# A change to a kernel

A Trainium2 kernel in raw Bass. Each change is traced through the code before it is run; then its result is given, and at the end why.

## The inputs

The reference program's inputs, by name, type and shape:

~~~text
x: float32 [128, 128, 384]
adj: bool [128, 128, 128]
L0_gnn_W: float32 [12, 384, 32]
L0_gnn_b: float32 [32]
L0_gnn_w_src: float32 [12, 32, 1]
L0_gnn_w_dst: float32 [12, 32, 1]
L0_gnn_H_w: float32 [384, 384]
L0_gnn_H_b: float32 [384]
L1_gnn_Wq: float32 [384, 384]
L1_gnn_bq: float32 [384]
L1_gnn_Wk: float32 [384, 384]
L1_gnn_bk: float32 [384]
L1_gnn_Wv: float32 [384, 384]
L1_gnn_bv: float32 [384]
L1_gnn_Wf: float32 [384, 384]
L1_gnn_bf: float32 [384]
~~~

## The kernel

This version passes the check below. Parts that the changes do not touch are left out, as marked.

~~~python
from contextlib import ExitStack
import concourse.bass as bass
from concourse import mybir
ALU = mybir.AluOpType
ACT = mybir.ActivationFunctionType
AX_X = mybir.AxisListType.X
F32 = mybir.dt.float32
BF16 = mybir.dt.bfloat16
F16 = mybir.dt.float16
I32 = mybir.dt.int32
RMAX = bass.bass_isa.ReduceOp.max
U8 = mybir.dt.uint8
P = 128
UNROLL = 4
EPS = 1e-5
MASKED0 = -999.0
NEG = -9e15
SLOPE = 0.2
PS = 1024.0
HS = 1024.0
W_TOP, V_TOP = 2.0 ** 13, 2.0 ** 5
W_H, W_G, W_Q, W_K, W_V, W_F, V0, V1, M_GB = range(9)
def program(nc, x, adj, W, b, w_src, w_dst, HwT, H_b, Wq, bq, Wk, bk, Wv, bv, Wf, bf, out):
    NB, N, D = x.shape
    E = b.shape[0]
    A = D // E
    HEADS = 6
    DH = D // HEADS
    KC = D // P
    HP = P // DH
    AB = 512 // N
    assert N == P and KC == 3 and A == 12 and E == 32 and HP == 2 and NB % UNROLL == 0
    SCALE = float(DH) ** -0.5
    with ExitStack() as ctx:
# ... lines 35 to 38 left out
        ident = sb("ident", [P, P])
        identb = sb("identb", [P, P], BF16)
# ... lines 41 to 46 left out
        fac = sb("fac", [P, 8])
        qkb = sb("qkb", [P, 2, KC])
        bvr = sb("bvr", [P, D])
        bfr = sb("bfr", [P, D])
        b0r = sb("b0r", [P, E])
        w_ds = sb("w_ds", [P, 2, D])
        sel_d = sb("sel_d", [96, A, P], BF16)
        one_s = sb("one_s", [96, A, P], BF16)
        sel_b = sb("sel_b", [96, P], BF16)
        hb = sb("hb", [96, D])
        hbp = sb("hbp", [96, D], BF16)
        hbr = sb("hbr", [96, D])
        hbm = sb("hbm", [96, D], BF16)
        mhalf = sb("mhalf", [P, 1])
        xin = sb("xin", [P, 4, D])
        adj8 = sb("adj8", [P, 4, N], U8)
        maskb = sb("maskb", [P, 4, N], BF16)
        h0 = sb("h0", [P, 4, D])
        xh = sb("xh", [P, 2, D])
        tg = sb("tg", [P, 2, D])
# ... lines 67 to 69 left out
        h0T = sb("h0T", [P, 2, 2, KC, N], F16)
        th = sb("th", [P, 2, D])
        ths = sb("ths", [P, 2, D])
        hs = sb("hs", [P, 2, A, E])
        hp32 = sb("hp32", [P, 2, A, E])
        hp = sb("hp", [P, 2, 2, A, E + 1], F16)
        sd32 = sb("sd32", [P, 2 * A])
        sdn = sb("sdn", [P, 2, 3, 32], BF16)
        sdp = sb("sdp", [96, 2, N], BF16)
        u2 = sb("u2", [P, 2, A, N])
        lk = sb("lk", [P, 2, A, N])
        p0 = sb("p0", [P, 2, A, N])
        p0T = sb("p0T", [P, 2, 2, A, N], F16)
        mx0 = sb("mx0", [P, 2, A])
        rd0 = sb("rd0", [P, 2, A])
# ... lines 85 to 88 left out
        x1 = sb("x1", [P, 2, D])
        x1b = sb("x1b", [P, 2, D])
        h1 = sb("h1", [P, 2, D])
        h1T = sb("h1T", [P, 2, 2, KC, N], F16)
        qkT = sb("qkT", [P, 2, 2, KC, N])
        vs = sb("vs", [P, 2, D])
        vp32 = sb("vp32", [P, 2, D])
        vp = sb("vp", [P, 2, 2, HEADS, DH + 1], F16)
        p1 = sb("p1", [P, 2, HP, KC, N])
        p1T = sb("p1T", [P, 2, 2, HP, KC, N], F16)
# ... lines 99 to 101 left out
        cx = sb("cx", [P, 2, D])
        cxT = sb("cxT", [P, 2, 2, KC, N], F16)
        outs = sb("outs", [P, 2, D])
        res = sb("res", [P, 2, D])
        bst = [sb(f"bst{i}", [P, 2, 6]) for i in range(2)]
        mv = [sb(f"mv{i}", [P, 2, 2]) for i in range(2)]
        ve = [sb(f"ve{i}", [P, 2, 1]) for i in range(2)]
        rstd = [sb(f"rstd{i}", [P, 2, 1]) for i in range(2)]
        nmr = [sb(f"nmr{i}", [P, 2, 1]) for i in range(2)]
# ... lines 111 to 125 stand in the diff
        setup_pool = sem("setup_pool")
        setup_dve = sem("setup_dve")
        maxima_done = sem("maxima_done")
        maxima_spread = sem("maxima_spread")
        scales_done = sem("scales_done")
        weights_done = sem("weights_done")
        x_loaded = [sem(f"x_loaded{i}") for i in range(4)]
        adj_loaded = [sem(f"adj_loaded{i}") for i in range(4)]
        stored = [sem(f"stored{i}") for i in range(2)]
        names = """bn0_done aggr0_done ve0_done rstd0_done nmr0_done h0_done xh_done mask_done
            h0T_mm h0T_done H_mm th_done hp_done gate_mm tg_done ths_done sd32_done sdhi_done sdr1_done
            sdmid_done sdlo_done sdT_mm sd_done h0Th_done h1Th_done cxTh_done z_mm u2a_done u2_done lka_done lk_done mx0a_done mx0_done p0a_done p0_done
            p0Ta_mm p0T_mm p0Tah_done p0Th_done p0Ta_done p0T_done p1Th_done hph_done hpl_done vh_done vl_done pv0_mm rd0_done feat_done fpos_done fexp_done elu_done eg_done x1_done sg_done hq_done hg_done c0_done
            bn1_done aggr1_done ve1_done rstd1_done nmr1_done h1_done x1b_done h1T_mm h1T_done qk_mm qk_done
            v_mm v_done sc_mm mx1_done mxn_done p1_done p1T_mm p1T_done pv1_mm rd1_done cx_done cxT_mm cxT_done
            out_mm hs_done vs_done outs_done res_done""".split()
        s = {n: sem(n) for n in names}
        def after(eng, name, g):
            if not isinstance(g, int) or 0 <= g < NB:
                eng.wait_ge(s[name], g + 1)
        def steps(eng, body):
# ... lines 147 to 150 left out
            with eng.Fori(2, NB // UNROLL - 1) as turn:
                for j in range(UNROLL):
                    body(turn * UNROLL + j, j, turn, lambda k: True)
# ... lines 154 to 157 left out
        def _(sp):
            def load(g, slot):
                sp.dma_start(xin[:, slot, :], x[g]).then_inc(x_loaded[slot], 16)
                sp.dma_start(adj8[:, slot, :], adj[g]).then_inc(adj_loaded[slot], 16)
            def on_rows(v, rows):
                return v.rearrange("(o n) -> o n", o=1).to_broadcast([rows, v.shape[0]])
            load(0, 0)
            for n, (dst, src) in enumerate([
# ... lines 166 to 170 left out
            def body(t, j, turn, live):
                if live(-2):
                    after(sp, "xh_done", t - 2)
                    after(sp, "mask_done", t - 2)
# ... lines 175 to 178 left out
            steps(sp, lambda t, j, turn, live: None if isinstance(t, int) and t < 0 else body(t, j, turn, live))
# ... lines 180 to 182 left out
        def _(pool):
            for n, m in enumerate((ident, identb, sel_d, one_s, sel_b)):
                nc.gpsimd.memset(m[:], 0.0).then_inc(setup_pool, 1)
            nc.gpsimd.memset(mhalf[:], -0.5).then_inc(setup_pool, 1)
            for m in (hp, vp):
# ... lines 188 to 191 left out
            for m in (ident, identb):
# ... lines 193 to 195 left out
            for r in range(3):
                for m, first in ((sel_d, 0), (one_s, A)):
                    nc.gpsimd.affine_select(out=m[:], in_=m[:], compare_op=ALU.not_equal, fill=1.0,
                                            base=-(32 * r + first), pattern=[[-1, A], [0, P]],
# ... lines 200 to 202 left out
                nc.gpsimd.affine_select(out=sel_b[:], in_=sel_b[:], compare_op=ALU.not_equal, fill=1.0,
                                        base=-32 * r, pattern=[[0, P]], channel_multiplier=1).then_inc(setup_pool, 1)
                count += 1
                pool.wait_ge(setup_pool, count)
            nc.gpsimd.memset(sdn[:], 0.0).then_inc(setup_pool, 1)
            pool.wait_ge(maxima_done, 1)
            nc.gpsimd.partition_all_reduce(wall[:], wmax[:], P, RMAX).then_inc(maxima_spread, 1)
            for n in (9, 10, 13):
# ... lines 211 to 216 stand in the diff
                    after(pool, "h0_done", t)
                    nc.gpsimd.tensor_tensor(xh[:, j % 2, :], xin[:, j, :], h0[:, j, :], ALU.add).then_inc(s["xh_done"], 1)
                if live(1):
                    g, i, k = t - 1, (j - 1) % 2, (j - 1) % 4
                    nc.gpsimd.tensor_scalar(sg[:, i, :], tg[:, i, :], 1.0, 0.5, ALU.add, ALU.mult).then_inc(s["sg_done"], 1)
                    nc.gpsimd.tensor_scalar(hq[:, i, :], h0[:, k, :], 1.0, 1.0, ALU.add, ALU.mult).then_inc(s["hq_done"], 1)
                    after(pool, "sg_done", g)
                    after(pool, "hq_done", g)
                    nc.gpsimd.tensor_tensor(hq[:, i, :], hq[:, i, :], sg[:, i, :], ALU.mult).then_inc(s["hg_done"], 1)
                    after(pool, "hg_done", g)
# ... lines 227 to 253 stand in the diff
                if live(0):
# ... lines 255 to 268 stand in the diff
                    if not isinstance(t, int) or t - 3 >= 2:
# ... lines 270 to 275 stand in the diff
            act.wait_ge(scales_done, 1)
            act.wait_ge(weights_done, 1)
            def body(t, j, turn, live):
                a, b_, c, d = t, t - 1, t - 2, t - 3
                i0, i1 = j % 2, (j + 1) % 2
# ... lines 281 to 297 stand in the diff
                    nc.scalar.activation(th[:, i0, :], ps[:, B_H, 0:D], ACT.Tanh,
                                         scale=inv[:, W_H:W_H + 1]).then_inc(s["th_done"], 1)
# ... lines 300 to 335 stand in the diff
                    after(act, "xh_done", t - 3)
# ... lines 337 to 356 stand in the diff
                    for h in range(HEADS):
                        n, m = h % 2, h // 2
# ... lines 359 to 367 stand in the diff
            count = 0
            def chain(instruction):
                nonlocal count
                count += 1
                instruction.then_inc(setup_dve, 1)
                dve.wait_ge(setup_dve, count)
            ts, tt, stt = nc.vector.tensor_scalar, nc.vector.tensor_tensor, nc.vector.scalar_tensor_tensor
            chain(nc.vector.memset(wmax[:], 0.0))
            for n, (col, src) in enumerate([(m, w32(m).rearrange("p c n -> p (c n)")) for m in range(6)]
                                           + [(M_GB, hb[:]), (V0, b0r[:]), (V1, bvr[:])]):
                dve.wait_ge(w_loaded[n], 16)
                last = nc.vector.tensor_reduce(wmax[0:src.shape[0], col:col + 1], src, AX_X, ALU.max,
                                               apply_absolute_value=True)
            last.then_inc(maxima_done, 1)
            dve.wait_ge(maxima_spread, 1)
            for dst, src in ((V0, W_H), (V1, W_V), (W_G, M_GB), (W_Q, W_K)):
# ... lines 384 to 388 left out
            chain(ts(scl[:, 0:6], scl[:, 0:6], W_TOP, None, ALU.mult))
            chain(ts(scl[:, 6:8], scl[:, 6:8], V_TOP, None, ALU.mult))
            chain(ts(inv[:, 0:6], wall[:, 0:6], 1.0 / (W_TOP * HS), None, ALU.mult))
            chain(ts(inv[:, 6:8], wall[:, 6:8], 1.0 / V_TOP, None, ALU.mult))
            for dst, f, other in ((W_H, inv, scl[:, V0:V0 + 1]), (W_V, inv, scl[:, V1:V1 + 1])):
                chain(tt(fac[:, dst:dst + 1], f[:, dst:dst + 1], other, ALU.mult))
            chain(stt(fac[:, W_F:W_F + 1], inv[:, W_F:W_F + 1], HS, inv[:, V1:V1 + 1], ALU.mult, ALU.mult))
            chain(ts(fac[:, W_G:W_G + 1], inv[:, W_G:W_G + 1], 0.5, None, ALU.mult))
            chain(ts(b0r[:], b0r[:], scl[:, V0:V0 + 1], None, ALU.mult))
            chain(ts(bvr[:], bvr[:], scl[:, V1:V1 + 1], None, ALU.mult))
# ... lines 399 to 401 left out
            chain(ts(hb[:], hb[:], scl[0:96, W_G:W_G + 1], HS, ALU.mult, ALU.mult))
            nc.vector.tensor_copy(hbp[:], hb[:]).then_inc(scales_done, 1)
            dve.wait_ge(scales_done, 1)
            chain(tt(hbr[:], hb[:], hbp[:], ALU.subtract))
            chain(nc.vector.tensor_copy(hbm[64:96], hbr[64:96]))
            chain(nc.vector.tensor_copy(hbp[32:64], hbr[32:64]))
            chain(tt(hbp[64:96], hbr[64:96], hbm[64:96], ALU.subtract))
            for m in range(6):
                chain(ts(whi[:, m], w32(m), scl[:, m:m + 1], None, ALU.mult))
                last = stt(wlo[:, m], w32(m), scl[:, m:m + 1], whi[:, m], ALU.mult, ALU.subtract)
            last.then_inc(weights_done, 1)
            def norm(k, src, g, i, between):
                nc.vector.bn_stats(bst[k][:, i, :], src).then_inc(s[f"bn{k}_done"], 1)
                after(dve, f"bn{k}_done", g)
                between()
                nc.vector.bn_aggr(mv[k][:, i, :], bst[k][:, i, :]).then_inc(s[f"aggr{k}_done"], 1)
                after(dve, f"aggr{k}_done", g)
                nc.vector.tensor_scalar(ve[k][:, i, :], mv[k][:, i, 1:2], EPS, None, ALU.add).then_inc(s[f"ve{k}_done"], 1)
            def norm_bias(k, g, i):
                after(dve, f"rstd{k}_done", g)
                nc.vector.scalar_tensor_tensor(nmr[k][:, i, :], mv[k][:, i, 0:1], -1.0, rstd[k][:, i, :],
                                               ALU.mult, ALU.mult).then_inc(s[f"nmr{k}_done"], 1)
            def low_part(name, low, source, scale, high, g):
                after(dve, f"{name}h_done", g)
                nc.vector.scalar_tensor_tensor(low, source, scale, high, ALU.mult,
                                               ALU.subtract).then_inc(s[f"{name}_done"], 1)
            pv1 = ps[:, B_PV1, 0:HEADS * (DH + 1)].rearrange("p (h e) -> p h e", e=DH + 1)
            def body(t, j, turn, live):
                a, b_, c, d = t, t - 1, t - 2, t - 3
                i0, i1 = j % 2, (j + 1) % 2
                if live(2):
                    pv = ps[:, B_PV0, 0:A * (E + 1)].rearrange("p (a e) -> p a e", e=E + 1)
                    after(dve, "pv0_mm", c)
                    nc.vector.reciprocal(rd0[:, i0, :], pv[:, :, E:E + 1]).then_inc(s["rd0_done"], 1)
                    after(dve, "rd0_done", c)
                    nc.vector.scalar_tensor_tensor(feat[:, i0, :].rearrange("p (a e) -> p a e", e=E), pv[:, :, 0:E],
                                                   inv[:, V0:V0 + 1], rd0[:, i0, :].unsqueeze(2).to_broadcast([P, A, E]),
                                                   ALU.mult, ALU.mult).then_inc(s["feat_done"], 1)
                    after(dve, "feat_done", c)
                    nc.vector.tensor_scalar(fpos[:, i0, :], feat[:, i0, :], 0.0, None, ALU.max).then_inc(s["fpos_done"], 1)
                if live(0):
                    low_part("h0T", h0T[:, i0, 1], bank(B_H0T), HS, h0T[:, i0, 0], a)
                if live(2):
                    after(dve, "fpos_done", c)
                    after(dve, "fexp_done", c)
                    nc.vector.scalar_tensor_tensor(eg[:, i0, :], fexp[:, i0, :], 1.0, fpos[:, i0, :], ALU.min,
                                                   ALU.add).then_inc(s["elu_done"], 1)
                    after(dve, "elu_done", c)
                    after(dve, "c0_done", c)
                    nc.vector.tensor_tensor(eg[:, i0, :], eg[:, i0, :], sg[:, i0, :], ALU.mult).then_inc(s["eg_done"], 1)
                    after(dve, "eg_done", c)
# ... lines 453 to 537 stand in the diff
            mm = nc.tensor.matmul
            pe.wait_ge(setup_pool, 21)
            pe.wait_ge(weights_done, 1)
            def transposes(dst, src):
                for c in range(KC):
                    last = nc.tensor.transpose(dst[:, c, :], src[:, c * P:(c + 1) * P], ident[:])
                return last
            def values_of(dst, pT, v):
                mm(dst, pT[:, 0, :], v[:, 0, :], start=True, stop=False)
                mm(dst, pT[:, 0, :], v[:, 1, :], start=False, stop=False)
                return mm(dst, pT[:, 1, :], v[:, 0, :], start=False, stop=True)
            def project(dst, name, xT, w, g, start=True):
                after(pe, f"{name}h_done", g)
                for c in range(KC):
                    for n, part in enumerate((whi, wlo)):
                        mm(dst, xT[:, 0, c, :], part[:, w, c, :], start=(start and c == 0 and n == 0), stop=False)
                after(pe, f"{name}_done", g)
                for c in range(KC):
                    last = mm(dst, xT[:, 1, c, :], whi[:, w, c, :], start=False, stop=(c == KC - 1))
                return last
# ... lines 558 to 593 stand in the diff
                            for n_, (part, x, k) in enumerate(terms):
                                last = mm(ps[:, B_QK + n, m * N:(m + 1) * N], part[:, w, k, m * P:(m + 1) * P],
# ... lines 596 to 618 stand in the diff
                        mm(bank(B_SC + n), identb[:], mk, start=True, stop=False)
                    for h in range(HEADS):
                        q = slice(DH * (h % 2), DH * (h % 2) + DH)
# ... lines 622 to 642 stand in the diff
                        last = values_of(ps[:, B_PV0, h * (E + 1):(h + 1) * (E + 1)],
                                         p0T[:, i1, :, h, :], hp[:, i1, :, h, :])
# ... lines 645 to 652 stand in the diff
           L1_gnn_Wk, L1_gnn_bk, L1_gnn_Wv, L1_gnn_bv, L1_gnn_Wf, L1_gnn_bf):
    import numpy as np
    import concourse.bacc as bacc
    from concourse import mybir as mb
    from concourse.bass_utils import run_bass_kernel_spmd
# ... lines 658 to 673 left out
    for name, v in arrays.items():
# ... lines 675 to 678 left out
    r = run_bass_kernel_spmd(nc, [{f"in_{k}": v for k, v in arrays.items()}], core_ids=[0])
    return r.results[0]["out_x"]
~~~

## The check

Each version is built for the chip and then run in the instruction-level simulator with its race detector on. The run must end, and the outputs must be finite and agree with the reference within bounds. A version can fail by a data race, a semaphore race, a deadlock, NaN or inf, wrong values, a read of memory that it has not written, or a refusal by the build. The simulator fills memory that was never written with NaN and refuses most reads of bytes that still belong to an earlier tile.

## Change 1, to the kernel above

~~~diff
--- before.py
+++ after.py
@@ -111,15 +111,15 @@
         ps = ctx.enter_context(nc.psum_tensor("ps", [P, 8, 512], F32))
         def bank(i, n=N, k=KC):
             return ps[:, i, 0:k * n].rearrange("p (c n) -> p c n", n=n)
-        B_H0T, B_GATE, B_H, B_SD, B_CTXT, B_OUT, B_PV1, B_PV0, B_H1T, B_V = 4, 4, 6, 3, 4, 0, 5, 5, 3, 7
-        B_P1T, B_QK, B_P0T, B_SC = 0, 1, 4, 0
+        B_H0T, B_GATE, B_H, B_SD, B_CTXT, B_OUT, B_PV1, B_PV0, B_H1T, B_V = 4, 4, 6, 2, 1, 5, 0, 5, 4, 6
+        B_P1T, B_QK, B_P0T, B_SC = 0, 0, (5, 6, 4), 0
         Z_BANKS = (2, 3, 7)
         def w32(m):
             return (u2, p0, lk)[m // 2][:, m % 2, 0:KC * D // N, :].rearrange("p a n -> p (a n)").rearrange(
                 "p (c n) -> p c n", n=D)
         p1T_banks = ps[:, B_P1T:B_P1T + 2, 0:KC * N].rearrange("p b (c n) -> p b c n", n=N)
-        p0T_banks = {"a": ps[:, B_P0T:B_P0T + 2, :].rearrange("p b (c n) -> p (b c) n", n=N),
-                     "": bank(B_P0T + 2, k=AB)}
+        p0T_banks = {"a": ps[:, B_P0T[0]:B_P0T[0] + 2, :].rearrange("p b (c n) -> p (b c) n", n=N),
+                     "": bank(B_P0T[2], k=AB)}
         heads_of = {"a": slice(0, 2 * AB), "": slice(2 * AB, A)}
         sdT_bank = ps[0:96, B_SD, 0:N // 2].bitcast(BF16)
         w_loaded = [sem(f"w_loaded{i}") for i in range(14)]
@@ -211,6 +211,27 @@
                 pool.wait_ge(w_loaded[n], 16)
             pool.wait_ge(scales_done, 1)
             def body(t, j, turn, live):
+                if live(0):
+                    after(pool, "th_done", t)
+                    after(pool, "sd32_done", t - 1)
+                    nc.gpsimd.tensor_tensor(ths[:], th[:, j % 2, :].unsqueeze(1).to_broadcast([P, 2, D]), w_ds[:],
+                                            ALU.mult).then_inc(s["ths_done"], 1)
+                if live(2):
+                    g, i = t - 2, (j - 2) % 2
+                    after(pool, "ve1_done", g)
+                    nc.gpsimd.tensor_tensor(rstd[1][:, i, :], ve[1][:, i, :], mhalf[:], ALU.pow).then_inc(s["rstd1_done"], 1)
+                if live(0):
+                    after(pool, "hs_done", t)
+                    nc.gpsimd.tensor_tensor(hp32[:, j % 2], hs[:, j % 2], b0r[:].unsqueeze(1).to_broadcast([P, A, E]),
+                                            ALU.add).then_inc(s["hp_done"], 1)
+                if live(-1):
+                    g, i, k = t + 1, (j + 1) % 2, (j + 1) % 4
+                    pool.wait_ge(adj_loaded[k], 16 * (turn + (1 if j == 3 else 0)) + 16)
+                    after(pool, "sc_mm", g - 4)
+                    after(pool, "ve0_done", g)
+                    nc.gpsimd.tensor_tensor(rstd[0][:, i, :], ve[0][:, i, :], mhalf[:], ALU.pow).then_inc(s["rstd0_done"], 1)
+                    nc.gpsimd.tensor_scalar(maskb[:, k, :], adj8[:, k, :], -1.0, -NEG, ALU.add,
+                                            ALU.mult).then_inc(s["mask_done"], 1)
                 if live(1):
                     after(pool, "tg_done", t - 1)
                 if live(0):
@@ -227,27 +248,6 @@
                     nc.gpsimd.tensor_tensor(c0[:, i, :], xh[:, i, :], hq[:, i, :], ALU.subtract).then_inc(s["c0_done"], 1)
                 if live(2):
                     g, i = t - 2, (j - 2) % 2
-                    after(pool, "ve1_done", g)
-                    nc.gpsimd.tensor_tensor(rstd[1][:, i, :], ve[1][:, i, :], mhalf[:], ALU.pow).then_inc(s["rstd1_done"], 1)
-                if live(0):
-                    after(pool, "th_done", t)
-                    after(pool, "sd32_done", t - 1)
-                    nc.gpsimd.tensor_tensor(ths[:], th[:, j % 2, :].unsqueeze(1).to_broadcast([P, 2, D]), w_ds[:],
-                                            ALU.mult).then_inc(s["ths_done"], 1)
-                if live(0):
-                    after(pool, "hs_done", t)
-                    nc.gpsimd.tensor_tensor(hp32[:, j % 2], hs[:, j % 2], b0r[:].unsqueeze(1).to_broadcast([P, A, E]),
-                                            ALU.add).then_inc(s["hp_done"], 1)
-                if live(-1):
-                    g, i, k = t + 1, (j + 1) % 2, (j + 1) % 4
-                    pool.wait_ge(adj_loaded[k], 16 * (turn + (1 if j == 3 else 0)) + 16)
-                    after(pool, "sc_mm", g - 4)
-                    after(pool, "ve0_done", g)
-                    nc.gpsimd.tensor_tensor(rstd[0][:, i, :], ve[0][:, i, :], mhalf[:], ALU.pow).then_inc(s["rstd0_done"], 1)
-                    nc.gpsimd.tensor_scalar(maskb[:, k, :], adj8[:, k, :], -1.0, -NEG, ALU.add,
-                                            ALU.mult).then_inc(s["mask_done"], 1)
-                if live(2):
-                    g, i = t - 2, (j - 2) % 2
                     after(pool, "x1_done", g)
                     after(pool, "res_done", g - 2)
                     nc.gpsimd.tensor_tensor(x1b[:, i, :], x1[:, i, :], bfr[:], ALU.add).then_inc(s["x1b_done"], 1)
@@ -255,14 +255,6 @@
                     after(pool, "hph_done", t)
                     nc.gpsimd.tensor_tensor(hp[:, j % 2, 1, :, 0:E], hp32[:, j % 2], hp[:, j % 2, 0, :, 0:E],
                                             ALU.subtract).then_inc(s["hpl_done"], 1)
-                if live(2):
-                    after(pool, "vs_done", t - 2)
-                    nc.gpsimd.tensor_tensor(vp32[:, j % 2, :], vs[:, j % 2, :], bvr[:], ALU.add).then_inc(s["v_done"], 1)
-                if live(2):
-                    after(pool, "vh_done", t - 2)
-                    nc.gpsimd.tensor_tensor(vp[:, j % 2, 1, :, 0:DH], vp32[:, j % 2, :].rearrange("p (h e) -> p h e", e=DH),
-                                            vp[:, j % 2, 0, :, 0:DH],
-                                            ALU.subtract).then_inc(s["vl_done"], 1)
                 if live(3):
                     after(pool, "x1b_done", t - 3)
                     after(pool, "outs_done", t - 3)
@@ -270,6 +262,14 @@
                         pool.wait_ge(stored[(j - 3) % 2], 32 * turn + 16 * ((j - 3) // 2))
                     nc.gpsimd.tensor_tensor(res[:, (j - 3) % 2, :], outs[:, (j - 3) % 2, :], x1b[:, (j - 3) % 2, :],
                                             ALU.add).then_inc(s["res_done"], 1)
+                if live(2):
+                    after(pool, "vs_done", t - 2)
+                    nc.gpsimd.tensor_tensor(vp32[:, j % 2, :], vs[:, j % 2, :], bvr[:], ALU.add).then_inc(s["v_done"], 1)
+                if live(2):
+                    after(pool, "vh_done", t - 2)
+                    nc.gpsimd.tensor_tensor(vp[:, j % 2, 1, :, 0:DH], vp32[:, j % 2, :].rearrange("p (h e) -> p h e", e=DH),
+                                            vp[:, j % 2, 0, :, 0:DH],
+                                            ALU.subtract).then_inc(s["vl_done"], 1)
             steps(pool, body)
         @block.scalar
         def _(act):
@@ -281,17 +281,6 @@
                 if live(2):
                     after(act, "feat_done", c)
                     nc.scalar.activation(fexp[:, i0, :], feat[:, i0, :], ACT.Exp).then_inc(s["fexp_done"], 1)
-                if live(1):
-                    after(act, "z_mm", b_)
-                    after(act, "lk_done", b_ - 2)
-                    after(act, "lka_done", b_ - 2)
-                    nc.scalar.mul(u2[:, i1, 2 * AB:A, :], bank(Z_BANKS[2], k=AB), SLOPE).then_inc(s["u2_done"], 1)
-                    nc.scalar.mul(u2[:, i1, 0:2 * AB, :],
-                                  ps[:, Z_BANKS[0]:Z_BANKS[0] + 2, :].rearrange("p b (c n) -> p (b c) n", n=N),
-                                  SLOPE).then_inc(s["u2a_done"], 1)
-                if live(3):
-                    after(act, "p1T_mm", d)
-                    nc.scalar.mul(p1T[:, i1, 0], p1T_banks, PS).then_inc(s["p1Th_done"], 1)
                 if live(0):
                     after(act, "H_mm", a)
                     after(act, "ths_done", a - 2)
@@ -300,36 +289,54 @@
                 if live(0):
                     nc.scalar.activation(hs[:, i0], ps[:, B_H, 0:D].rearrange("p (a e) -> p a e", e=E), ACT.Identity,
                                          scale=fac[:, W_H:W_H + 1]).then_inc(s["hs_done"], 1)
+                if live(0):
+                    after(act, "gate_mm", a)
+                    after(act, "sg_done", a - 2)
+                    nc.scalar.activation(tg[:, i0, :], ps[:, B_GATE, 0:D], ACT.Tanh,
+                                         scale=fac[:, W_G:W_G + 1]).then_inc(s["tg_done"], 1)
+                if live(3):
+                    after(act, "p1T_mm", d)
+                    nc.scalar.mul(p1T[:, i1, 0], p1T_banks, PS).then_inc(s["p1Th_done"], 1)
+                if live(1):
+                    after(act, "p0T_mm", b_ - 2)
+                    after(act, "mx0_done", b_)
+                    for h in range(2 * AB, A):
+                        last = nc.scalar.activation(p0[:, i1, h, :], lk[:, i1, h, :], ACT.Exp, bias=mx0[:, i1, h:h + 1])
+                    last.then_inc(s["p0_done"], 1)
+                if live(1):
+                    for part, heads in heads_of.items():
+                        after(act, f"p0T{part}_mm", b_)
+                        nc.scalar.mul(p0T[:, i1, 0, heads, :], p0T_banks[part], PS).then_inc(s[f"p0T{part}h_done"], 1)
+                if live(0):
+                    after(act, "sdT_mm", a)
+                    after(act, "z_mm", a - 2)
+                    nc.scalar.copy(sdp[:, i0, :], sdT_bank).then_inc(s["sd_done"], 1)
+                if live(3):
+                    after(act, "cxT_mm", d)
+                    nc.scalar.copy(cxT[:, i1, 0], bank(B_CTXT)).then_inc(s["cxTh_done"], 1)
                 if live(2):
                     after(act, "nmr1_done", c)
                     after(act, "h1T_mm", c - 2)
                     nc.scalar.activation(h1[:, i0, :], x1[:, i0, :], ACT.Relu, bias=nmr[1][:, i0, :],
                                          scale=rstd[1][:, i0, :]).then_inc(s["h1_done"], 1)
                 if live(0):
-                    after(act, "gate_mm", a)
-                    after(act, "sg_done", a - 2)
-                    nc.scalar.activation(tg[:, i0, :], ps[:, B_GATE, 0:D], ACT.Tanh,
-                                         scale=fac[:, W_G:W_G + 1]).then_inc(s["tg_done"], 1)
+                    after(act, "hp_done", a)
+                    nc.scalar.copy(hp[:, i0, 0, :, 0:E], hp32[:, i0]).then_inc(s["hph_done"], 1)
+                if live(3):
+                    after(act, "out_mm", d)
+                    nc.scalar.activation(outs[:, i1, :], ps[:, B_OUT, 0:D], ACT.Identity,
+                                         scale=fac[:, W_F:W_F + 1]).then_inc(s["outs_done"], 1)
+                if live(0):
+                    after(act, "z_mm", a)
+                    after(act, "lk_done", a - 2)
+                    after(act, "lka_done", a - 2)
+                    nc.scalar.mul(u2[:, i0, 2 * AB:A, :], bank(Z_BANKS[2], k=AB), SLOPE).then_inc(s["u2_done"], 1)
+                    nc.scalar.mul(u2[:, i0, 0:2 * AB, :],
+                                  ps[:, Z_BANKS[0]:Z_BANKS[0] + 2, :].rearrange("p b (c n) -> p (b c) n", n=N),
+                                  SLOPE).then_inc(s["u2a_done"], 1)
                 if live(2):
                     after(act, "h1T_mm", c)
                     nc.scalar.mul(h1T[:, i0, 0], bank(B_H1T), HS).then_inc(s["h1Th_done"], 1)
-                if live(0):
-                    after(act, "hp_done", a)
-                    nc.scalar.copy(hp[:, i0, 0, :, 0:E], hp32[:, i0]).then_inc(s["hph_done"], 1)
-                if live(3):
-                    after(act, "cxT_mm", d)
-                    nc.scalar.copy(cxT[:, i1, 0], bank(B_CTXT)).then_inc(s["cxTh_done"], 1)
-                if live(1):
-                    after(act, "p0T_mm", b_ - 2)
-                    for part, heads in heads_of.items():
-                        after(act, f"mx0{part}_done", b_)
-                        for h in range(heads.start, heads.stop):
-                            last = nc.scalar.activation(p0[:, i1, h, :], lk[:, i1, h, :], ACT.Exp, bias=mx0[:, i1, h:h + 1])
-                        last.then_inc(s[f"p0{part}_done"], 1)
-                if live(2):
-                    after(act, "v_mm", c)
-                    nc.scalar.activation(vs[:, i0, :], ps[:, B_V, 0:D], ACT.Identity,
-                                         scale=fac[:, W_V:W_V + 1]).then_inc(s["vs_done"], 1)
                 if live(-1):
                     after(act, "nmr0_done", t + 1)
                     after(act, "hq_done", t - 3)
@@ -337,20 +344,21 @@
                     nc.scalar.activation(h0[:, (j + 1) % 4, :], xin[:, (j + 1) % 4, :], ACT.Relu,
                                          bias=nmr[0][:, i1, :], scale=rstd[0][:, i1, :]).then_inc(s["h0_done"], 1)
                 if live(0):
-                    after(act, "sdT_mm", a)
-                    after(act, "z_mm", a - 2)
-                    nc.scalar.copy(sdp[:, i0, :], sdT_bank).then_inc(s["sd_done"], 1)
-                if live(3):
-                    after(act, "out_mm", d)
-                    nc.scalar.activation(outs[:, i1, :], ps[:, B_OUT, 0:D], ACT.Identity,
-                                         scale=fac[:, W_F:W_F + 1]).then_inc(s["outs_done"], 1)
+                    after(act, "p0T_mm", a - 2)
+                    after(act, "mx0a_done", a)
+                    for h in range(0, 2 * AB):
+                        last = nc.scalar.activation(p0[:, i0, h, :], lk[:, i0, h, :], ACT.Exp, bias=mx0[:, i0, h:h + 1])
+                    last.then_inc(s["p0a_done"], 1)
+                if live(2):
+                    after(act, "v_mm", c)
+                    nc.scalar.activation(vs[:, i0, :], ps[:, B_V, 0:D], ACT.Identity,
+                                         scale=fac[:, W_V:W_V + 1]).then_inc(s["vs_done"], 1)
                 if live(2):
                     after(act, "v_done", c)
                     nc.scalar.copy(vp[:, i0, 0, :, 0:DH], vp32[:, i0, :].rearrange("p (h e) -> p h e", e=DH)).then_inc(s["vh_done"], 1)
-                if live(1):
-                    for part, heads in heads_of.items():
-                        after(act, f"p0T{part}_mm", b_)
-                        nc.scalar.mul(p0T[:, i1, 0, heads, :], p0T_banks[part], PS).then_inc(s[f"p0T{part}h_done"], 1)
+                if live(-1):
+                    after(act, "h0T_mm", t + 1)
+                    nc.scalar.mul(h0T[:, i1, 0], bank(B_H0T), HS).then_inc(s["h0Th_done"], 1)
                 if live(2):
                     after(act, "mxn_done", c)
                     after(act, "p1T_mm", c - 2)
@@ -359,9 +367,6 @@
                         last = nc.scalar.activation(p1[:, i0, n, m, :], bank(B_SC + n)[:, m, :], ACT.Exp,
                                                     bias=mxn[:, i0, n, m:m + 1], scale=SCALE)
                     last.then_inc(s["p1_done"], 1)
-                if live(-1):
-                    after(act, "h0T_mm", t + 1)
-                    nc.scalar.mul(h0T[:, i1, 0], bank(B_H0T), HS).then_inc(s["h0Th_done"], 1)
             steps(act, body)
         @block.vector
         def _(dve):
@@ -453,85 +458,93 @@
                     after(dve, "x1b_done", c - 2)
                     after(dve, "h1_done", c - 2)
                     nc.vector.tensor_tensor(x1[:, i0, :], eg[:, i0, :], c0[:, i0, :], ALU.add).then_inc(s["x1_done"], 1)
-                def leaky_last():
-                    if live(1):
-                        after(dve, "u2_done", b_)
-                        after(dve, "p0_done", b_ - 2)
-                        nc.vector.scalar_tensor_tensor(lk[:, i1, 2 * AB:A, :], bank(Z_BANKS[2], k=AB), MASKED0,
-                                                       u2[:, i1, 2 * AB:A, :], ALU.max, ALU.max).then_inc(s["lk_done"], 1)
-                if live(2):
-                    after(dve, "x1_done", c)
-                    norm(1, x1[:, i0, :], c, i0, leaky_last)
-                else:
-                    leaky_last()
                 if live(3):
                     low_part("p1T", p1T[:, i1, 1], p1T_banks, PS, p1T[:, i1, 0], d)
-                if live(1):
-                    after(dve, "u2a_done", b_)
-                    after(dve, "p0_done", b_ - 2)
-                    nc.vector.scalar_tensor_tensor(
-                        lk[:, i1, 0:2 * AB, :],
-                        ps[:, Z_BANKS[0]:Z_BANKS[0] + 2, :].rearrange("p b (c n) -> p (b c) n", n=N), MASKED0,
-                        u2[:, i1, 0:2 * AB, :], ALU.max, ALU.max).then_inc(s["lka_done"], 1)
-                if live(2):
-                    norm_bias(1, c, i0)
+                if live(0):
+                    after(dve, "ths_done", a)
+                    nc.vector.tensor_reduce(sd32[:], ths[:].rearrange("p k (a e) -> p (k a) e", e=E), AX_X,
+                                            ALU.add).then_inc(s["sd32_done"], 1)
                 if live(3):
                     after(dve, "pv1_mm", d)
                     nc.vector.reciprocal(rd1[:, i1, :], pv1[:, :, DH:DH + 1]).then_inc(s["rd1_done"], 1)
+                if live(0):
+                    after(dve, "sd32_done", a)
+                    after(dve, "sdT_mm", a - 2)
+                    nc.vector.tensor_copy(sdn[:, i0, 0, 0:2 * A], sd32[:]).then_inc(s["sdhi_done"], 1)
+                if live(3):
                     after(dve, "rd1_done", d)
                     nc.vector.tensor_tensor(cx[:, i1, :].rearrange("p (h e) -> p h e", e=DH), pv1[:, :, 0:DH],
                                             rd1[:, i1, :].unsqueeze(2).to_broadcast([P, HEADS, DH]),
                                             ALU.mult).then_inc(s["cx_done"], 1)
+                if live(0):
+                    after(dve, "sdhi_done", a)
+                    nc.vector.tensor_tensor(sd32[:], sd32[:], sdn[:, i0, 0, 0:2 * A], ALU.subtract).then_inc(s["sdr1_done"], 1)
+                if live(2):
+                    after(dve, "x1_done", c)
+                    nc.vector.bn_stats(bst[1][:, i0, :], x1[:, i0, :]).then_inc(s["bn1_done"], 1)
+                if live(0):
+                    after(dve, "sdr1_done", a)
+                    nc.vector.tensor_copy(sdn[:, i0, 1, 0:2 * A], sd32[:]).then_inc(s["sdmid_done"], 1)
+                if live(2):
+                    after(dve, "bn1_done", c)
+                if live(0):
+                    after(dve, "sdmid_done", a)
+                    nc.vector.tensor_tensor(sdn[:, i0, 2, 0:2 * A], sd32[:], sdn[:, i0, 1, 0:2 * A], ALU.subtract).then_inc(s["sdlo_done"], 1)
+                if live(2):
+                    nc.vector.bn_aggr(mv[1][:, i0, :], bst[1][:, i0, :]).then_inc(s["aggr1_done"], 1)
+                    after(dve, "aggr1_done", c)
+                    nc.vector.tensor_scalar(ve[1][:, i0, :], mv[1][:, i0, 1:2], EPS, None, ALU.add).then_inc(s["ve1_done"], 1)
                 if live(1):
-                    after(dve, "lka_done", b_)
-                    nc.vector.tensor_reduce(mx0[:, i1, 0:2 * AB], lk[:, i1, 0:2 * AB, :], AX_X, ALU.max,
-                                            negate=True).then_inc(s["mx0a_done"], 1)
-                if live(2):
-                    low_part("h1T", h1T[:, i0, 1], bank(B_H1T), HS, h1T[:, i0, 0], c)
+                    low_part("p0Ta", p0T[:, i1, 1, heads_of["a"], :], p0T_banks["a"], PS, p0T[:, i1, 0, heads_of["a"], :], b_)
+                if live(2):
+                    norm_bias(1, c, i0)
                 if live(3):
                     low_part("cxT", cxT[:, i1, 1], bank(B_CTXT), 1.0, cxT[:, i1, 0], d)
-                def maximum_last():
+                def last_heads():
                     if live(1):
-                        after(dve, "lk_done", b_)
-                        nc.vector.tensor_reduce(mx0[:, i1, 2 * AB:A], lk[:, i1, 2 * AB:A, :], AX_X, ALU.max,
-                                                negate=True).then_inc(s["mx0_done"], 1)
+                        low_part("p0T", p0T[:, i1, 1, heads_of[""], :], p0T_banks[""], PS, p0T[:, i1, 0, heads_of[""], :], b_)
                 if live(-1):
                     k = (j + 1) % 4
                     dve.wait_ge(x_loaded[k], 16 * (turn + (1 if j == 3 else 0)) + 16)
-                    norm(0, xin[:, k, :], t + 1, i1, maximum_last)
+                    norm(0, xin[:, k, :], t + 1, i1, last_heads)
                 else:
-                    maximum_last()
+                    last_heads()
                 if live(-1):
                     norm_bias(0, t + 1, i1)
-                if live(0):
-                    hi, mid, lo = (sdn[:, i0, r, 0:2 * A] for r in range(3))
-                    after(dve, "ths_done", a)
-                    nc.vector.tensor_reduce(sd32[:], ths[:].rearrange("p k (a e) -> p (k a) e", e=E), AX_X,
-                                            ALU.add).then_inc(s["sd32_done"], 1)
-                    after(dve, "sd32_done", a)
-                    after(dve, "sdT_mm", a - 2)
-                    nc.vector.tensor_copy(hi, sd32[:]).then_inc(s["sdhi_done"], 1)
-                    after(dve, "sdhi_done", a)
-                    nc.vector.tensor_tensor(sd32[:], sd32[:], hi, ALU.subtract).then_inc(s["sdr1_done"], 1)
-                    after(dve, "sdr1_done", a)
-                    nc.vector.tensor_copy(mid, sd32[:]).then_inc(s["sdmid_done"], 1)
-                    after(dve, "sdmid_done", a)
-                    nc.vector.tensor_tensor(lo, sd32[:], mid, ALU.subtract).then_inc(s["sdlo_done"], 1)
+                if live(2):
+                    low_part("h1T", h1T[:, i0, 1], bank(B_H1T), HS, h1T[:, i0, 0], c)
+                if live(0):
+                    after(dve, "u2_done", a)
+                    after(dve, "p0_done", a - 2)
+                    nc.vector.scalar_tensor_tensor(lk[:, i0, 2 * AB:A, :], bank(Z_BANKS[2], k=AB), MASKED0,
+                                                   u2[:, i0, 2 * AB:A, :], ALU.max, ALU.max).then_inc(s["lk_done"], 1)
+                if live(0):
+                    after(dve, "u2a_done", a)
+                    after(dve, "p0_done", a - 2)
+                    nc.vector.scalar_tensor_tensor(
+                        lk[:, i0, 0:2 * AB, :],
+                        ps[:, Z_BANKS[0]:Z_BANKS[0] + 2, :].rearrange("p b (c n) -> p (b c) n", n=N), MASKED0,
+                        u2[:, i0, 0:2 * AB, :], ALU.max, ALU.max).then_inc(s["lka_done"], 1)
                 if live(2):
                     after(dve, "qk_mm", c)
                     nc.vector.scalar_tensor_tensor(qkT[:, i0, :, :, :],
                                                    ps[:, B_QK:B_QK + 2, 0:KC * N].rearrange("p b (c n) -> p b c n", n=N),
                                                    inv[:, W_Q:W_Q + 1], qkb[:].unsqueeze(3).to_broadcast([P, 2, KC, N]),
                                                    ALU.mult, ALU.add).then_inc(s["qk_done"], 1)
+                if live(0):
+                    after(dve, "lka_done", a)
+                    nc.vector.tensor_reduce(mx0[:, i0, 0:2 * AB], lk[:, i0, 0:2 * AB, :], AX_X, ALU.max,
+                                            negate=True).then_inc(s["mx0a_done"], 1)
+                if live(0):
+                    after(dve, "lk_done", a)
+                    nc.vector.tensor_reduce(mx0[:, i0, 2 * AB:A], lk[:, i0, 2 * AB:A, :], AX_X, ALU.max,
+                                            negate=True).then_inc(s["mx0_done"], 1)
                 if live(2):
                     scores = ps[:, B_SC:B_SC + 2, 0:KC * N].rearrange("p b (c n) -> p b c n", n=N)
                     after(dve, "sc_mm", c)
                     nc.vector.tensor_reduce(mx1[:, i0, :, :], scores, AX_X, ALU.max).then_inc(s["mx1_done"], 1)
                     after(dve, "mx1_done", c)
                     nc.vector.tensor_scalar(mxn[:, i0, :, :], mx1[:, i0, :, :], -SCALE, None, ALU.mult).then_inc(s["mxn_done"], 1)
-                if live(1):
-                    for part, heads in heads_of.items():
-                        low_part(f"p0T{part}", p0T[:, i1, 1, heads, :], p0T_banks[part], PS, p0T[:, i1, 0, heads, :], b_)
             steps(dve, body)
         @block.tensor
         def _(pe):
@@ -558,36 +571,64 @@
             def body(t, j, turn, live):
                 a, b_, c, d = t, t - 1, t - 2, t - 3
                 i0, i1 = j % 2, (j + 1) % 2
+                if live(0):
+                    after(pe, "vs_done", t - 3)
+                    project(ps[:, B_H, 0:D], "h0T", h0T[:, i0], W_H, a).then_inc(s["H_mm"], 1)
+                if live(0):
+                    mm(ps[:, B_GATE, 0:D], sel_b[:], hbp[:], start=True, stop=False)
+                    project(ps[:, B_GATE, 0:D], "h0T", h0T[:, i0], W_G, a, start=False).then_inc(s["gate_mm"], 1)
                 if live(3):
                     after(pe, "p1_done", d)
                     for h in range(HEADS):
                         last = nc.tensor.transpose(bank(B_P1T + h % 2)[:, h // 2, :], p1[:, i1, h % 2, h // 2, :], ident[:])
                     last.then_inc(s["p1T_mm"], 1)
-                if live(0):
-                    project(ps[:, B_H, 0:D], "h0T", h0T[:, i0], W_H, a).then_inc(s["H_mm"], 1)
-                if live(0):
-                    mm(ps[:, B_GATE, 0:D], sel_b[:], hbp[:], start=True, stop=False)
-                    project(ps[:, B_GATE, 0:D], "h0T", h0T[:, i0], W_G, a, start=False).then_inc(s["gate_mm"], 1)
+                if live(1):
+                    after(pe, "p0a_done", b_)
+                    after(pe, "feat_done", c)
+                    after(pe, "hs_done", a)
+                    for h in range(A):
+                        if h == 2 * AB:
+                            after(pe, "p0_done", b_)
+                            after(pe, "tg_done", a)
+                        last = nc.tensor.transpose(bank(B_P0T[h // AB], k=AB)[:, h % AB, :], p0[:, i1, h, :], ident[:])
+                        if h == 2 * AB - 1:
+                            last.then_inc(s["p0Ta_mm"], 1)
+                    last.then_inc(s["p0T_mm"], 1)
                 if live(3):
                     after(pe, "p1T_done", d)
                     after(pe, "vl_done", d)
-                    after(pe, "feat_done", c)
                     for h in range(HEADS):
                         last = values_of(ps[:, B_PV1, h * (DH + 1):(h + 1) * (DH + 1)],
                                          p1T[:, i1, :, h % 2, h // 2, :], vp[:, i1, :, h, :])
                     last.then_inc(s["pv1_mm"], 1)
+                if live(0):
+                    after(pe, "sdlo_done", a)
+                    after(pe, "lka_done", t - 1)
+                    nc.tensor.transpose(sdT_bank, sdn[:, i0].rearrange("p r m -> p (r m)"), identb[:]).then_inc(s["sdT_mm"], 1)
+                if live(0):
+                    after(pe, "sd_done", a)
+                    after(pe, "mask_done", a)
+                    after(pe, "lk_done", t - 1)
+                    mk = maskb[:, j, :].unsqueeze(1).to_broadcast([P, AB, N])
+                    for n, z in enumerate(Z_BANKS):
+                        zb = bank(z, k=AB)
+                        mm(zb, sdp[:, i0, :], one_s[:, n * AB:(n + 1) * AB, :], start=True, stop=False)
+                        mm(zb, identb[:], mk, start=False, stop=False)
+                        for h in range(AB):
+                            last = mm(zb[:, h, :], sel_d[:, n * AB + h, :], sdp[:, i0, :], start=False, stop=(h == AB - 1))
+                    last.then_inc(s["z_mm"], 1)
+                if live(3):
+                    after(pe, "cx_done", d)
+                    transposes(bank(B_CTXT), cx[:, i1, :]).then_inc(s["cxT_mm"], 1)
                 if live(2):
                     after(pe, "h1_done", c)
-                    after(pe, "lka_done", t - 1)
+                    after(pe, "p0T_done", b_)
                     transposes(bank(B_H1T), h1[:, i0, :]).then_inc(s["h1T_mm"], 1)
-                if live(2):
-                    after(pe, "lk_done", t - 1)
-                    project(ps[:, B_V, 0:D], "h1T", h1T[:, i0], W_V, c).then_inc(s["v_mm"], 1)
-                if live(3):
-                    after(pe, "cx_done", d)
-                    after(pe, "tg_done", t)
-                    transposes(bank(B_CTXT), cx[:, i1, :]).then_inc(s["cxT_mm"], 1)
-                if live(2):
+                if live(3):
+                    after(pe, "p0Ta_done", b_)
+                    project(ps[:, B_OUT, 0:D], "cxT", cxT[:, i1], W_F, d).then_inc(s["out_mm"], 1)
+                if live(2):
+                    after(pe, "h1T_done", c)
                     for n, w in enumerate((W_Q, W_K)):
                         for m in range(KC):
                             terms = [(part, x, k) for part, x in ((whi, 0), (wlo, 0), (whi, 1)) for k in range(KC)]
@@ -596,23 +637,10 @@
                                           h1T[:, i0, x, k, :], start=(n_ == 0),
                                           stop=(n_ == 3 * KC - 1))
                     last.then_inc(s["qk_mm"], 1)
-                if live(3):
-                    project(ps[:, B_OUT, 0:D], "cxT", cxT[:, i1], W_F, d).then_inc(s["out_mm"], 1)
-                if live(0):
-                    after(pe, "sdlo_done", a)
-                    nc.tensor.transpose(sdT_bank, sdn[:, i0].rearrange("p r m -> p (r m)"), identb[:]).then_inc(s["sdT_mm"], 1)
-                if live(1):
-                    after(pe, "p0a_done", b_)
-                    after(pe, "hs_done", a)
-                    for h in range(A):
-                        if h == 2 * AB:
-                            after(pe, "p0_done", b_)
-                        last = nc.tensor.transpose(bank(B_P0T + h // AB, k=AB)[:, h % AB, :], p0[:, i1, h, :], ident[:])
-                        if h == 2 * AB - 1:
-                            last.then_inc(s["p0Ta_mm"], 1)
-                    last.then_inc(s["p0T_mm"], 1)
-                if live(2):
-                    after(pe, "outs_done", t - 3)
+                if live(2):
+                    after(pe, "p0T_done", b_)
+                    project(ps[:, B_V, 0:D], "h1T", h1T[:, i0], W_V, c).then_inc(s["v_mm"], 1)
+                if live(2):
                     after(pe, "qk_done", c)
                     mk = maskb[:, (j - 2) % 4, :].unsqueeze(1).to_broadcast([P, KC, N])
                     for n in range(HP):
@@ -622,21 +650,10 @@
                         last = mm(bank(B_SC + h % 2)[:, h // 2, :], qkT[q, i0, 0, h // 2, :], qkT[q, i0, 1, h // 2, :],
                                   start=False, stop=(h >= HEADS - HP))
                     last.then_inc(s["sc_mm"], 1)
-                if live(0):
-                    after(pe, "sd_done", a)
-                    after(pe, "mask_done", a)
-                    after(pe, "vs_done", t - 2)
-                    mk = maskb[:, j, :].unsqueeze(1).to_broadcast([P, AB, N])
-                    for n, z in enumerate(Z_BANKS):
-                        zb = bank(z, k=AB)
-                        mm(zb, sdp[:, i0, :], one_s[:, n * AB:(n + 1) * AB, :], start=True, stop=False)
-                        mm(zb, identb[:], mk, start=False, stop=False)
-                        for h in range(AB):
-                            last = mm(zb[:, h, :], sel_d[:, n * AB + h, :], sdp[:, i0, :], start=False, stop=(h == AB - 1))
-                    last.then_inc(s["z_mm"], 1)
                 if live(1):
                     after(pe, "p0Ta_done", b_)
                     after(pe, "hpl_done", b_)
+                    after(pe, "outs_done", d)
                     for h in range(A):
                         if h == 2 * AB:
                             after(pe, "p0T_done", b_)
@@ -645,8 +662,6 @@
                     last.then_inc(s["pv0_mm"], 1)
                 if live(-1):
                     after(pe, "h0_done", t + 1)
-                    after(pe, "tg_done", t)
-                    after(pe, "p0T_done", b_)
                     transposes(bank(B_H0T), h0[:, (j + 1) % 4, :]).then_inc(s["h0T_mm"], 1)
             steps(pe, body)
 def kernel(x, adj, L0_gnn_W, L0_gnn_b, L0_gnn_w_src, L0_gnn_w_dst, L0_gnn_H_w, L0_gnn_H_b, L1_gnn_Wq, L1_gnn_bq,
~~~

### Trace

1. Hunks in order.
- PSUM map: H0T, GATE, H1T in bank 4; H, V in 6; SD 2; CTXT 1; OUT, PV0 5; PV1 0; P1T, QK, SC in 0-1; P0T (5,6,4); Z 2,3,7.
- Pool: ths, rstd1, hp, rstd0 and mask move to the front; vp32 and vp-low move behind res.
- Act: u2 and the first eight p0 heads move one stage earlier (a, slot i0); the last four p0 heads stay at b_; the rest is reordered.
- DVE: lk and mx0 move to stage a; the sd chain is interleaved with norm 1; the p0T low parts come earlier.
- PE: blocks are reordered and z moves up, with changed bank waits.

2. Names and shapes. `B_P0T[h // AB]` with AB=4, A=12 gives banks 5, 6, 4. The view `B_P0T[0]:B_P0T[0] + 2` is banks 5-6, heads 0-7, and `bank(B_P0T[2])` is bank 4, heads 8-11. Writer and readers agree.

3. Banks 0-1, middle trip t. P1T(t-3) overwrites SC(t-3): `after(pe, "p1_done", d)`, and p1 itself waited for mxn, hence mx1. PV1(t-3) in bank 0 follows `p1T_done`. cxT in bank 1 also follows that wait, and then `cx_done`. QK(t-2) rewrites both: PV1's reads ended at cx_done, and CTXT's reads at cxT_done inside OUT's `project`. SC waits `qk_done`. OUT has left bank 0, so the removed outs_done wait is not needed there.

4. Banks 2, 3, 7. sdT(t) lands in bank 2 over z(t-1): `lka_done` t-1 is waited, and lka followed u2a. z(t) waits `sd_done` (sdT was read) and `lk_done` t-1 (bank 7, where lk followed u2). Act and DVE never read one of these banks together.

5. Bank 4. h0T(t) reads end at h0T_done inside H's project, before the gate's first mm. P0T head 8 waits `tg_done` a. h1T waits `p0T_done` b_. h0T(t+1) follows h1T_done and, in PV0, p0T_done. The removed `tg_done` before h0T matters at t=0, where P0T is not live: gate(0) is in bank 4 and h0T(1) waits only `h0_done` 1. Act runs tg(0) before h0(1) in that trip, and its queue is strict FIFO by the Trainium skill's PSUM page, so h0_done 1 covers the read. H(0) in bank 6 before H(1) is covered likewise.

6. Bank 6. H(t) waits `vs_done` t-3; P0T(t-2) was waited through p0Ta_done in trip t-1. P0T(t-1) waits `hs_done` a, with th ahead of hs on Act. V(t-2) waits p0T_done b_. At t=2 OUT is not live, so p0Ta_done(1) has not yet been waited there; DVE runs the p0Ta low part before p0T, and Act runs p0Tah before p0Th, so p0T_done(1) covers both.
 Epilogue, t=NB: H is not live, so its vs_done wait vanishes while P0T(NB-1) writes bank 6 over V(NB-3). PE has just waited p1_done(NB-3), and Act issues vs before p1 in one trip, so the read is finished. At t=NB+1, V(NB-1) over V(NB-2) is covered by p1_done(NB-2).

7. Bank 5. P0T(t-1) over PV0(t-2): `feat_done` c. OUT over P0T: `p0Ta_done`. PV0 over OUT: `outs_done` d. Epilogue, t=NB+1: P0T is dead, so feat_done(NB-1) is not waited, yet OUT(NB-2) writes over PV0(NB-1). Its first mm comes after only cxTh_done, not cxT_done. PE had waited cx_done(NB-2) for cxT, and DVE issues cx(d) after feat(c) in the same trip; covered. At t=NB+2, OUT(NB-1) over OUT(NB-2): cxTh(NB-1) follows outs(NB-2) on Act. Covered.

8. Stage shift, SBUF slots. u2[i0] for a waits lk and lka of a-2. lk[i0] waits `p0_done` a-2; p0a(a-2) ran a trip before p0(a-2) on Act, so both readers are included. mx0[i0] follows lk, so its bias readers are gone. p0[i0, 0:8] waits p0T_mm a-2, and p0[i1, 8:12] waits p0T_mm b_-2. PE reads slot i1 for b_, and (t-1)%2 is i1. Correct.

9. Interleaved sd chain: sd32, sdhi, sdr1, sdmid, sdlo each wait for their predecessor. ths is one buffer, guarded by `sd32_done` t-1. `bn1_done` precedes bn_aggr and `aggr1_done` precedes ve1.

10. Pool moves. rstd[0] slot (t+1)%2 is overwritten before xh(t) now. Its reader h0(t-1) was waited by Pool for xh(t-1) in trip t-1, and DVE's nmr0 write inherits that through rstd0_done. c0 and sg of t-1 need x1(t-3): waited for x1b in trip t-1. hs[i0] is read by hp(a-2), and Act waited hp_done a-2 for hph. outs[i1] needs res(t-5): Act waited v_done(t-3) in trip t-1, and Pool runs v after res. maskb waits sc_mm t-3. hp high for a needs PV0(a-2), which H_mm(a) follows on PE. The w32 views of u2, p0, lk are released by weights_done.

11. Deadlock, one steady trip. DVE feat and h0T-low need only earlier trips, and Act's fexp(c) needs feat(c). PE H, gate; Act th, hs, tg; Pool ths. PE P1T; Act p1Th; DVE p1T-low, sd32. Act p0(b_) needs mx0(b_) of trip t-1, so P0T finishes. PV1 needs vl(t-3), from Pool's trip t-1. DVE cx and sdlo; PE sdT; Act sd; PE z, cxT. Act cxTh, then h1 needs nmr1, whose rstd1 is Pool's second instruction. DVE cxT-low and norm 0 need x_loaded, p0Th and rstd0; rstd0 follows hp(t), which needs only hs(t). PE h1T, OUT; Act outs, u2, h1Th. DVE h1T-low, lk, lka, then qk, with qk_mm free since QK needs only h1T_done. mx0a then frees Act's p0a. PE V, SC, PV0, h0T(t+1) need outs and h0, both ahead of p0a on Act. vs, v, vh, vl, h0Th and p1 close the trip. No cycle.

12. The loads. SP waits xh_done and mask_done t-2; the load lines after them are left out and unchanged. If they fill slot (t+2)%4, Pool's earlier mask(t+1) needs a load gated by earlier trips only.

13. Operands: bank moves keep every matmul output within one bank, Pool touches no PSUM, and no dtype changes. Each `start=True` group in a shared bank begins after the previous group of that bank is finished, so cleared bits cost nothing.

14. Weighing: every removed wait has a replacement, or is implied by in-order completion on one engine. The riskiest new accesses are the epilogue writes of banks 5 and 6, closed by `after(pe, "cx_done", d)` and `after(pe, "p1_done", d)`. What remains is dependence on same-engine FIFO order being accepted by the detector. The forecast is a pass.

Verdict before the run: it passes the check (chance of passing: 86 in 100).

### Result

The version passed the check.

## Why change 1 passed

A near version read memory that it had not written, or went out of bounds:

~~~text
RuntimeError: Attempt to read data for sbuf tensor h1T (id: 59) accessed memory that's uninitialized
~~~

From that version to this one:

~~~diff
--- before.py
+++ after.py
@@ -629,4 +629,5 @@
                     project(ps[:, B_OUT, 0:D], "cxT", cxT[:, i1], W_F, d).then_inc(s["out_mm"], 1)
                 if live(2):
+                    after(pe, "h1T_done", c)
                     for n, w in enumerate((W_Q, W_K)):
                         for m in range(KC):
~~~

The place most easily broken is QK's read of `h1T[:, i0, x, k, :]`. Before the change, V's `project(..., "h1T", ...)` ran ahead of QK on the same engine and waited for `h1Th_done` and `h1T_done`, so QK needed no wait of its own. The change puts QK ahead of V and adds `after(pe, "h1T_done", c)`. That one wait covers both halves. DVE's `low_part("h1T", ...)` first waits `h1Th_done` from Act's copy into `h1T[:, i0, 0]`, and it increments `h1T_done` when its own write of `h1T[:, i0, 1]` completes.

The near version lacks only that line, and its message names `h1T` as uninitialized. The first such read is likely in trip t=2, for graph 0 in slot 0. OUT is not live there, so QK directly follows the h1T transposes into bank 4 on PE, and nothing makes PE wait for Act or DVE to fill `h1T`. In trip t=3 slot 1 is likewise not yet guaranteed to be written, and from t=4 on a read without the wait could see a slot's older contents (not run).

The rule comes from the code: a consumer moved ahead of the block whose wait it relied on needs that wait itself, or another wait ahead of it that covers the same writes. The Trainium skill's big-picture page adds that engines run in parallel and synchronize only through semaphores.

On a chip. No chip run of this version is shown, and a pass in the simulator leaves that open.

The trace in hindsight. The forecast was right. No single step decided it: steps 3 to 10 closed the bank and slot reuses, and step 11 the order of waits. The trace is incomplete at the point the near version exposes. Step 11 says "QK needs only h1T_done", but as a liveness remark. No step asks who writes `h1T` before the moved QK, and step 14 names the epilogue writes of banks 5 and 6 as riskiest. Step 12 rests on left-out load lines, as it says. The pass settles, in the simulator, step 14's doubt about relying on same-engine order for banks 5 and 6, and shows no cycle in step 11's order.

To carry over. When a matmul block is moved ahead of another that reads the same SBUF operand, check whether its read relied on the other block's wait, and find the wait that now covers both the high and the low half in the first live trip.
